# A change to a kernel

A Trainium2 kernel in raw Bass. Each change is traced through the code before it is run; then its result is given, and at the end why.

## The inputs

From the reference program:

~~~python
kernel_name = 'mk_adaln_ffn_d1_seqx_r8_f12fe8'
~~~

The reference program's inputs, by name, type and shape:

~~~text
x: float32 [4, 256, 128]
fside_16xSxS_0: float32 [16, 256, 256]
cond_64: float32 [4, 64]
mask_BxS_bk0: bool [4, 256]
L0_cond_g_in: float32 [128]
L0_cond_null_attn_bias: float32 [16]
L0_cond_Wq: float32 [128, 1024]
L0_cond_Wkv: float32 [128, 128]
L0_cond_Wo: float32 [1024, 128]
L0_cond_g_out: float32 [128]
L0_ffn_w_q: float32 [1024, 128]
L0_ffn_w_k: float32 [256, 128]
L0_ffn_w_v: float32 [256, 128]
L0_ffn_w_o: float32 [128, 1024]
L0_ffn_g1: float32 [128]
L0_ffn_g2: float32 [128]
L0_ffn_w_gate: float32 [8, 128]
L0_ffn_w1: float32 [8, 448, 128]
L0_ffn_w3: float32 [8, 448, 128]
L0_ffn_w2: float32 [8, 128, 448]
~~~

## The kernel

This version passes the check below. Parts that the changes do not touch are left out, as marked.

~~~python
from contextlib import ExitStack
import numpy as np
import concourse.bass as bass
from concourse import mybir
F32 = mybir.dt.float32
F32R = mybir.dt.float32r
BF16 = mybir.dt.bfloat16
U8 = mybir.dt.uint8
ALU = mybir.AluOpType
ACT = mybir.ActivationFunctionType
AX = mybir.AxisListType
P = 128
# ... lines 13 to 16 left out
def build(nc, x, bias, cond, mask, g_in, null_bias, Wq, Wkv, Wo, g_out, w_q, w_k, w_v, w_o,
          g1, g2, w_gate, w1, w3, w2, rope_tok, rope_feat, out, dbg=None):
    B, N, D = x.shape
    T = B * N // P
    NT = B * N
    DH = cond.shape[1]
    HA = bias.shape[0]
    PAIRS_A = HA // 2
    HB = w_q.shape[0] // D
    KVH = w_k.shape[0] // D
# ... lines 27 to 32 left out
    WG0 = T * E
    assert (B, N, D, DH) == (4, 256, P, 64) and FG == 7 and 2 * TAIL == P
    ctx = ExitStack()
    with ctx:
# ... lines 37 to 44 left out
        gout_b = sb("gout_b", [P, D])
        nk_b = sb("nk_b", [P, DH])
        vn_b = sb("vn_b", [P, DH])
        vn_c = sb("vn_c", [P, 1])
        nb_b = sb("nb_b", [P, HA])
        mask_u = sb("mask_u", [P, B, N], U8)
        x_sb = sb("x_sb", [P, T, D])
        xh = sb("xh", [P, T, D])
        xnT = sb("xnT", [P, NT])
        stats = sb("stats", [P, T, 6])
        mv = sb("mv", [P, T, 2])
        rstd = sb("rstd", [P, T])
        minus_half = sb("minus_half", [P, T])
        wkv_sb = sb("wkv_sb", [P, 2 * DH])
# ... lines 59 to 63 left out
        v_sb = sb("v_sb", [P, T, DH])
        wq_full = sb("wq_full", [P, HA * DH])
        u_sb = sb("u_sb", [P, HA])
        snull = sb("snull", [P, T, HA])
# ... lines 68 to 78 left out
        y_sb = sb("y_sb", [P, T, D])
        ssq = sb("ssq", [P, T])
# ... lines 81 to 94 left out
        kv_sb = sb("kv_sb", [P, T, 2 * KVH, D])
        k_rot = sb("k_rot", [P, T, KVH, D])
# ... lines 97 to 106 left out
        lg = sb("lg", [P, T, E])
        lgm = sb("lgm", [P, T])
        gates = px[0][:].rearrange("p k c -> p (k c)")
        above = gates[:, 0:512].rearrange("p (t e f) -> p t e f", t=T, e=E)
        equal = gates[:, 512:1024].rearrange("p (t e f) -> p t e f", t=T, e=E)
        below = sb("below", [P, E, E])
        rank = sb("rank", [P, T, E])
        rw = sb("rw", [P, T, E])
        rsm = sb("rsm", [P, T])
        hx = wq_full[:].rearrange("p (t d) -> p t d", t=T)
# ... lines 117 to 134 left out
        def ev(name):
            if name not in sems:
                sems[name] = sem(name)
            return sems[name]
        s_x, s_small, s_wkv, s_wqf, s_wo, s_mask = (sem(n) for n in
# ... lines 140 to 182 left out
            b = (0, 4, 4, 6)[order(kv, half)]
            return ps[:, b:b + 2, :].rearrange("p b (t g c) -> p (b t) g c", t=2, g=2)
        def key_bank(o):
            return 7 if o else 0
        def q_bank(f, k):
            return ((6, 7), (6, 2), (2, 4), (5, 4))[f][k] if f < 4 else 7
        W_KINDS = ((0, HB), (HB, 2 * KVH), (HB + 2 * KVH, HB))
        W_SLOTS = (tuple(range(3, 13)) + (14,), (13, 15) + tuple(range(16, 23)) + (24, 26),
                   (23, 25) + tuple(range(27, 35)) + (36,))
        W_ORDER = sorted((slot, kind, step) for kind in range(3) for step, slot in enumerate(W_SLOTS[kind]))
        W_PLACE = {(kind, step): n for n, (_, kind, step) in enumerate(W_ORDER)}
        def positive(n):
            return not isinstance(n, int) or n > 0
        def load13(eng, n):
            for j, w in enumerate((w1, w3)):
                both = w[bass.ts(n, 2)]
                whole = both[:, 0:FULL * P, :].rearrange("e (c p) d -> p e c d", p=P)
                for e in range(2):
                    eng.dma_start(w13[n][:, j * FG + 4 * e:j * FG + 4 * e + FULL, :], whole[:, e]).then_inc(ev(f"w13_in_{n}"), 16)
                    eng.dma_start(w13[n][e * TAIL:(e + 1) * TAIL, j * FG + FULL, :], both[e, FULL * P:FFN, :]).then_inc(ev(f"w13_in_{n}"), 16)
        def load2(eng, n):
            src = w2[bass.ts(n, 2)].rearrange("e (r a) f -> (e r) (a f)", a=2)
            eng.dma_start(w2_at[n % 2], src).then_inc(ev(f"w2_in_{n}"), 16)
        LOADS_13 = 8 * 16
        @block.sync
# ... lines 208 to 214 stand in the diff
                sp.dma_start(mask_u[DH * h:DH * h + 1], mask.partition_broadcast(1)).then_inc(s_mask, 16)
            for n, (dst, src) in enumerate([
                    (wraw[:, 0:HB, :], w_q.rearrange("(h p) d -> p h d", p=P)),
                    (wraw[:, HB:HB + KVH, :], w_k.rearrange("(h p) d -> p h d", p=P)),
                    (wraw[:, HB + KVH:HB + 2 * KVH, :], w_v.rearrange("(h p) d -> p h d", p=P)),
                    (wraw[:, HB + 2 * KVH:GB, :], w_o.rearrange("p (h d) -> p h d", d=D)),
                    (g1_c[:], g1.rearrange("(d o) -> d o", o=1)),
                    (g2_c[:], g2.rearrange("(d o) -> d o", o=1)),
                    (cs_tok[:], rope_tok.rearrange("(i p) a d -> p i a d", p=P)),
                    (cs_feat[:], rope_feat),
# ... lines 225 to 230 stand in the diff
            sp.dma_start(sq_swap[half:P, :], q_stat[0:half, 2, 0:HB]).then_inc(ev("scales_swapped"), 16)
            sp.wait_ge(ev("wo_turned"), 1)
            load13(sp, 0)
            sp.wait_ge(ev("k_turned"), KVH * 2)
            load2(sp, 0)
            sp.wait_ge(ev("ints13"), 1)
            load13(sp, 1)
            sp.wait_ge(ev("mixed_b"), UNITS_B)
            load2(sp, 1)
            load13(sp, 2)
            sp.wait_ge(ev("w2_turned"), 2)
            load2(sp, 2)
            sp.wait_ge(ev("ints13"), 2)
            load13(sp, 3)
            sp.wait_ge(ev("w2_turned"), 4)
            load2(sp, 3)
            tiles_of_out = out.rearrange("b (i p) d -> p (b i) d", p=P)
            for h in range(2):
                half = slice(h * (T // 2), (h + 1) * (T // 2))
                sp.wait_ge(ev("added_1"), E - 1 + h)
                sp.dma_start(tiles_of_out[:, half, :], hx[:, half, :]).then_inc(s_out, 16)
            sp.wait_ge(s_out, 32)
        @block.gpsimd
        def _(pool):
            pool.memset(masked[:], 0.0).then_inc(ev("mask_zeroed"), 1)
# ... lines 256 to 272 left out
            def inverse_root(dst, mean, n):
                pool.tensor_scalar(dst, mean, EPS, None, ALU.add).then_inc(ev("eps_added"), 1)
                roots[0] += 1
                pool.wait_ge(ev("eps_added"), roots[0])
                return pool.tensor_tensor(dst, dst, minus_half[:, 0:n], ALU.pow)
            def root_of_variance(half):
                hs = slice(half * 4, half * 4 + 4)
                pool.wait_ge(ev("ln2_stats"), half + 1)
                inverse_root(rstd[:, hs], mv[:, hs, 1], 4).then_inc(ev("ln2_root"), 1)
            def root_of_squares(name, half):
                hs = slice(half * 4, half * 4 + 4)
                pool.wait_ge(ev(name + "_sum"), half + 1)
                inverse_root(rstd[:, hs], ssq[:, hs], 4).then_inc(ev(name + "_root"), 1)
            for half in range(2):
                hs = slice(half * 4, half * 4 + 4)
                pool.wait_ge(s_dve0, 8 * half + 8)
                inverse_root(rstd[:, hs], mv[:, hs, 1], 4).then_inc(ev("rstd_ready"), 1)
            def mask_bias(hp, i):
# ... lines 291 to 294 left out
                pool.tensor_tensor(b, b, causal[:].unsqueeze(1).to_broadcast([P, 2, P]), ALU.add).then_inc(ev(f"bias{i}_masked"), 1)
# ... lines 296 to 314 left out
            def rope_sum(p, hd):
# ... lines 316 to 319 left out
                pool.tensor_tensor(qrT[p % 3][:, hd, :], qa[f % 2][:], qb[f % 2][:], ALU.add).then_inc(ev("q_summed"), 1)
# ... lines 321 to 333 left out
            def key_products(kv, half):
                pool.wait_ge(ev("k_dequantised"), order(kv, half) + 1)
                h = D // 2
                ts = slice(half * 4, half * 4 + 4)
# ... lines 338 to 348 left out
            def key_sum(kv, half):
                ts = slice(half * 4, half * 4 + 4)
# ... lines 351 to 353 left out
                pool.tensor_tensor(kr, kr, r, ALU.add).then_inc(ev("k_ready"), 1)
            def split(name, half, done):
                pool.wait_ge(ev(name), half * 2 + 2)
                cols = slice(half * HALF, (half + 1) * HALF)
                pool.tensor_tensor(x_lo[:, cols], xnT[:, cols], x_hi[:, cols].bitcast(F32), ALU.subtract).then_inc(ev(done), 1)
            root_of_variance(0)
            root_of_squares("rms1", 0)
            root_of_variance(1)
            split("xn1_ready", 0, "x_split")
            root_of_squares("rms1", 1)
            pool.wait_ge(ev("rms1_scaled"), 8)
            rope_sum(0, 0)
            pool.wait_ge(ev("kv_ints"), 1)
            rope_sum(0, 1)
            key_products(0, 0)
            key_sum(0, 0)
            rope_sum(1, 0)
            rope_sum(1, 1)
            for n in range(UNITS_B):
                if n:
                    normalise_b(n - 1)
                if n // 2 + 2 < 2 * PAIRS_B:
                    rope_sum(n // 2 + 2, n % 2)
                if n == 0:
                    split("xn1_ready", 1, "x_split")
                if n in (2, 6, 10):
                    keys = {2: (1, 0), 6: (0, 1), 10: (1, 1)}[n]
                    key_products(*keys)
                    key_sum(*keys)
                if n == 11:
                    scale13(0)
# ... lines 385 to 393 stand in the diff
            for n in range(2, E // 2):
                scale2(n)
# ... lines 396 to 412 stand in the diff
            for half in range(2):
                act.wait_ge(s_pe0, 4 * half + 4)
                act.activation(xnT[:, half * HALF:(half + 1) * HALF], ps[:, half, :], ACT.Copy,
                               scale=gin_c[:, 0:1]).then_inc(s_act0, 1)
            def exps(hp, u):
                i, bh, W = unit(u)
                act.wait_ge(s_max, hp * 4 + u + 1)
                for k in range(4):
                    ins = act.activation(px[u][:, k, 0:W + 1], px[u][:, k, 0:W + 1], ACT.Exp, bias=negm[u][:, k:k + 1], scale=-1.0,
                                         accum_out=sums[u][:, k:k + 1])
                ins.then_inc(s_exp, 1)
            def turned_copy(hp, u):
                act.wait_ge(s_turn, hp * 4 + u + 1)
                if not (hp * 4 + u < 2):
                    act.wait_ge(s_pv, hp * 4 + u - 1)
                act.activation(pt[u % 2][:, 0:4, :], ps[:, 4, :].rearrange("p (k c) -> p k c", k=4), ACT.Copy).then_inc(s_pta, 1)
            def mix_copy(hp, u):
                i, bh, W = unit(u)
                if not bh and not alone(hp, u):
                    return
                act.wait_ge(s_pv, hp * 4 + u + 1)
                n = 1 if alone(hp, u) else 2
                first = 2 * bh if alone(hp, u) else 0
                dst = oT[:, hp, :].rearrange("p (b i c) -> p b i c", b=B, i=2)[:, first:first + 2 * n, i, :]
                act.activation(dst, ps[:, 6, first * P:(first + 2 * n) * P].rearrange("p (b c) -> p b c", c=P), ACT.Identity,
                               bias=vn_c[:, 0:1]).then_inc(s_oev, 1)
# ... lines 439 to 443 left out
            def load_bias(hp, i):
                src = bias[bass.ts(hp, 2), i * P:(i + 1) * P, 0:(i + 1) * P].rearrange("h q k -> q h k")
                act.dma_start(bias_sb[i][:], src).then_inc(s_bias1 if i else s_bias0, 16)
# ... lines 447 to 456 left out
                act.wait_ge(ev("w_chain"), len(W_ORDER))
                g = HB + (hp - 5) * 4 + u
                act.activation(wraw[:, g, :], wraw[:, g, :], ACT.Copy, scale=q_stat[:, 2, g:g + 1]).then_inc(ev("w_dequantised"), 1)
            def pair(hp, last=False):
                for u in range(4):
                    after(mix_copy, hp, u, 4)
                    after(turned_copy_a, hp, u, 3)
                    if u == 3 and not last:
                        q_copy(hp + 1, 0)
                    after(exps, hp, u, 1)
                    scale_weights(hp * 4 + u)
                    if 5 <= hp < 5 + (GB - HB) // 4:
                        dequantise_b(hp, u)
                    if u == 0 and hp:
                        load_bias(hp, 0)
                    if last:
                        continue
                    if u == 2:
                        load_bias(hp + 1, 1)
                    if u == 3:
                        q_copy(hp + 1, 1)
            def turned_copy_a(hp, u):
                if u < 2:
                    turned_copy(hp, u)
            q_copy(0, 0)
# ... lines 482 to 487 stand in the diff
            pair(PAIRS_A - 1, last=True)
            exps(PAIRS_A - 1, 3)
            mix_copy(PAIRS_A - 1, 0)
            for u in range(1, 4):
                turned_copy_a(PAIRS_A - 1, u)
                mix_copy(PAIRS_A - 1, u)
            halves = [slice(4 * h, 4 * h + 4) for h in range(2)]
            def square_sums(name, half):
                act.wait_ge(ev(name + "_y"), half + 1)
                for t in range(4 * half, 4 * half + 4):
                    ins = act.activation(squares[:, t * D:(t + 1) * D], y_sb[:, t, :], ACT.Square, scale=float(D) ** -0.5,
                                         accum_out=ssq[:, t:t + 1])
                ins.then_inc(ev(name + "_sum"), 1)
            def transposed_copy(half, bank, gain, done):
                cols = slice(half * HALF, (half + 1) * HALF)
                for dst in (xnT, x_hi):
                    act.activation(dst[:, cols], ps[:, bank, :], ACT.Copy, scale=gain[:, 0:1]).then_inc(ev(done), 1)
            act.wait_ge(ev("wq_turned"), 1)
            turned = ps[:, 4, :].bitcast(BF16).rearrange("p (h c) -> p h c", h=HB)
            act.activation(wqT[:], turned, ACT.Copy).then_inc(ev("wqT_ready"), 1)
            half = P // 2
            act.activation(wqrT[:, :, 0:half], turned[:, :, half:P], ACT.Copy).then_inc(ev("wqT_ready"), 1)
            act.activation(wqrT[:, :, half:P], turned[:, :, 0:half], ACT.Copy).then_inc(ev("wqT_ready"), 1)
            act.wait_ge(ev("wkv_turned"), 1)
            act.activation(wkvT[:], ps[:, 5, :], ACT.Copy).then_inc(ev("wkvT_ready"), 1)
# ... lines 513 to 518 left out
            def scale_kv(kv, half):
                act.wait_ge(ev("kv_inverse"), order(kv, half) + 1)
                for t in range(4):
                    for g in range(2):
                        dst = kv_sb[:, half * 4 + t, g * KVH + kv, :]
                        src = kv_psum(kv, half)[:, t, g, :] if order(kv, half) == 0 else dst
                        ins = act.activation(dst, src, ACT.Copy, scale=kv_stat[:, 3, kv, half, t * 2 + g:t * 2 + g + 1])
                ins.then_inc(ev("kv_scaled"), 1)
            def dequantise_kv(kv, half):
                act.wait_ge(ev("kv_ints"), order(kv, half) + 1)
                for g in range(2):
                    for t in range(4):
                        dst = kv_sb[:, half * 4 + t, g * KVH + kv, :]
                        ins = act.activation(dst, dst, ACT.Copy, scale=kv_stat[:, 2, kv, half, t * 2 + g:t * 2 + g + 1])
                    ins.then_inc(ev(("k_dequantised", "v_dequantised")[g]), 1)
# ... lines 534 to 544 left out
            scale_kv(0, 0)
            copy_kv(0, 1)
            dequantise_kv(0, 0)
            copy_kv(1, 1)
            copy_keys(0, 0)
            scale_kv(1, 0)
            def exps_b(n):
                i, half, hp, W, u = unit_b(n)
                act.wait_ge(ev("max_b"), n + 1)
                if n >= 4:
                    act.wait_ge(ev("turned_b"), n - 3)
                for k in range(4):
                    src = ps[:, k // 2, (k % 2) * W:(k % 2 + 1) * W] if i else ps[:, 2, k * W:(k + 1) * W]
                    ins = act.activation(px[u][:, k, 0:W], src, ACT.Exp, bias=negm[u][:, k:k + 1],
                                         accum_out=sums[u][:, k:k + 1])
                ins.then_inc(ev("exp_b"), 1)
            def turned_copy_b(n):
                if 4 in banks_b(n):
                    act.wait_ge(ev("turned_b"), n + 1)
                    if n >= 2:
                        act.wait_ge(ev("mixed_b"), n - 1)
                    act.activation(pt[n % 2][:, 0:4, :], ps[:, 4, :].rearrange("p (k c) -> p k c", k=4), ACT.Copy).then_inc(ev("copied_act_b"), 1)
            def mix_copy_b(n):
                i, half, hp, W, u = unit_b(n)
                act.wait_ge(ev("mixed_b"), n + 1)
                for hd in range(2):
                    dst = oT[:, 2 * hp + hd, :].rearrange("p (b i c) -> p b i c", b=B, i=2)[:, 2 * half:2 * half + 2, i, :]
                    ins = act.activation(dst, ps[:, 6, hd * 2 * P:(hd + 1) * 2 * P].rearrange("p (b c) -> p b c", b=2), ACT.Copy)
                ins.then_inc(ev("mix_copied_b"), 1)
            for n in range(UNITS_B):
                if n >= 3:
# ... lines 576 to 587 stand in the diff
            exps_b(last)
            mix_copy_b(last - 3)
            turned_copy_b(last - 2)
            square_sums("rms2", 0)
            mix_copy_b(last - 2)
            turned_copy_b(last - 1)
            mix_copy_b(last - 1)
            act.wait_ge(ev("wg_turned"), 1)
            act.activation(wgT[:], ps[:, 7, WG0:WG0 + E], ACT.Copy).then_inc(ev("wgT_ready"), 1)
            act.wait_ge(ev("rms2_turned"), 1)
            transposed_copy(0, 0, g2_c, "hn_ready")
            mix_copy_b(last)
            def copy13(n, part):
                act.wait_ge(ev("w13_turned"), 2 * n + part + 1)
                act.activation(w13T[n % 2][part], ps[:, 4 + part, :].bitcast(BF16)[:, 0:FG * P].rearrange("p (g c) -> p g c", c=P),
                               ACT.Copy).then_inc(ev("w13T_ready"), 1)
            def dequantise2(n, groups):
                if groups[0] == 0:
                    act.wait_ge(ev("ints2"), n + 1)
                for g in groups:
                    ins = act.activation(w2r[n][:, g, :], w2r[n][:, g, :], ACT.Copy, scale=st[n % 2][:, 2, 2 * FG + g:2 * FG + g + 1])
                if groups[-1] == FG - 1:
                    ins.then_inc(ev("w2_dequantised"), 1)
            def copy2(n, part):
                act.wait_ge(ev("w2_turned"), 2 * n + part + 1)
                natural = w2T[n % 2].rearrange("p c (r a) -> p c a r", a=2)
                if part == 0:
                    src = ps[:, 4, :].rearrange("p (c a e r) -> p e c a r", c=2, a=2, e=2)
                    for e in range(2):
                        ins = act.activation(natural[:, 4 * e:4 * e + 2], src[:, e], ACT.Copy)
                else:
                    src = ps[:, 5, 0:2 * P].rearrange("p (a e r) -> p e a r", a=2, e=2)
                    act.activation(natural[:, 2:FG:4], src, ACT.Copy)
# ... lines 621 to 665 left out
        def _(dve):
# ... lines 667 to 670 left out
            for half in range(2):
                if half:
                    dve.wait_ge(ev("second_half_of_x"), 16)
                else:
                    dve.wait_ge(s_x, 16)
                for t in range(half * 4, half * 4 + 4):
                    m0(dve.bn_stats(stats[:, t, :], x_sb[:, t, :]))
                for t in range(half * 4, half * 4 + 4):
                    dve.wait_ge(s_dve0, half * 4 + t + 1)
                    m0(dve.bn_aggr(mv[:, t, :], stats[:, t, :]))
            dve.wait_ge(s_wkv, 16)
            m0(dve.tensor_copy(wkk[:, 0:DH], wkv_sb[:, 0:DH]))
            m0(dve.tensor_copy(wkk[:, DH:P], wkv_sb[:, 0:DH]))
            for half in range(2):
                dve.wait_ge(ev("rstd_ready"), half + 1)
                for t in range(half * 4, half * 4 + 4):
                    m0(dve.tensor_scalar(xh[:, t, :], x_sb[:, t, :], mv[:, t, 0:1], rstd[:, t:t + 1], ALU.subtract, ALU.mult))
            dve.wait_ge(ev("null_key_in"), 16)
            dve.wait_ge(s_wqf, 16)
            prod = oT[:, 0, :]
            m0(dve.tensor_tensor(prod.rearrange("p (h c) -> p h c", h=HA), wq_full[:].rearrange("p (h c) -> p h c", h=HA),
                                 nk_b[:].unsqueeze(1).to_broadcast([P, HA, DH]), ALU.mult))
            dve.wait_ge(s_dve0, 27)
            m0(dve.tensor_reduce(u_sb[:], prod.rearrange("p (h c) -> p h c", h=HA), AX.X, ALU.add))
            dve.wait_ge(s_mask, 32)
            dve.wait_ge(ev("mask_zeroed"), 2)
            for h in range(2):
# ... lines 698 to 704 stand in the diff
            dve.wait_ge(s_dve0, 31)
            def values():
                dve.wait_ge(s_pe0, 13)
                m0(dve.tensor_tensor(v_sb[:], ps[:, 4:6, :].rearrange("p b (t c) -> p (b t) c", c=P)[:, :, DH:P],
                                     vn_b[:].unsqueeze(1).to_broadcast([P, T, DH]), ALU.subtract))
            def null_scores(hp, i, bh):
                return snull[:].rearrange("p (b i) h -> p b i h", i=2)[:, 2 * bh:2 * bh + 2, i, bass.ts(hp, 2)]
            def add(hp, u):
                i, bh, W = unit(u)
                if hp:
                    dve.wait_ge(s_turn, hp * 4 + u - 3)
                dve.tensor_reduce(px[u][:, :, W].rearrange("p (h b) -> p b h", b=2), null_scores(hp, i, bh).unsqueeze(3), AX.X, ALU.max)
                dve.wait_ge(s_scored, hp * 4 + u + 1)
                dve.wait_ge(ev(f"bias{i}_masked"), hp + 1)
                k = u % 2
                for hd in range(2):
                    for b2 in range(2):
                        n = 2 * hd + b2
                        ins = dve.tensor_tensor_reduce(px[u][:, n, 0:W], ps[:, 2 * k + hd, b2 * W:(b2 + 1) * W], bias_sb[i][:, hd, :],
                                                       -1.0, -MASKED, ALU.add, ALU.min, lowest[u][:, n:n + 1])
                ins.then_inc(s_added, 1)
            def rowmax(hp, u):
                i, bh, W = unit(u)
                dve.wait_ge(s_added, hp * 4 + u + 1)
                dve.tensor_tensor(negm[u][:].rearrange("p (h b) -> p b h", b=2), lowest[u][:].rearrange("p (h b) -> p b h", b=2),
                                  null_scores(hp, i, bh), ALU.min).then_inc(s_max, 1)
# ... lines 731 to 740 left out
            def pair(hp, last=False):
                for u in range(4):
                    after(turned_copy, hp, u, 3)
                    weight_step(hp * 8 + 2 * u)
                    add(hp, u)
# ... lines 746 to 750 left out
            def levels(st, done, count, step):
# ... lines 752 to 756 left out
                step(dve.tensor_scalar(st(4), st(4), MAGIC, MAGIC, ALU.add, ALU.min))
                step(dve.tensor_scalar(st(4), st(4), MAGIC - QMAX, None, ALU.max))
                return dve.tensor_scalar(st(5), st(4), -MAGIC, QMAX, ALU.add, ALU.add)
            def weight_step(slot):
# ... lines 761 to 766 left out
                at = slice(first_group, first_group + n)
                dst = wraw[:, at, :] if kind else wint[:]
# ... lines 769 to 789 left out
                elif i == 6:
                    ins = dve.tensor_scalar(first, first, MAGIC, MAGIC, ALU.add, ALU.min)
                elif i == 7:
                    ins = dve.tensor_scalar(first, first, MAGIC - QMAX, None, ALU.max)
                elif i == 8:
                    ins = dve.tensor_scalar(last, first, -MAGIC, QMAX, ALU.add, ALU.add)
                elif i == 9:
                    dve.wait_ge(ev("w_scaled"), sum(k[1] for k in W_KINDS[:kind + 1]) // 4)
                    ins = dve.scalar_tensor_tensor(out=w, in0=w, scalar=MAGIC, in1=wide(first), op0=ALU.add, op1=ALU.max)
                else:
                    ins = dve.scalar_tensor_tensor(out=dst, in0=w, scalar=-MAGIC, in1=wide(last), op0=ALU.add, op1=ALU.min)
# ... lines 801 to 813 left out
            def normalise_rms(name, half):
                dve.wait_ge(ev(name + "_root"), half + 1)
                hs = slice(half * 4, half * 4 + 4)
                for t in range(half * 4, half * 4 + 4):
                    dve.tensor_scalar(xh[:, t, :], y_sb[:, t, :], rstd[:, t:t + 1], None, ALU.mult).then_inc(ev(name + "_scaled"), 1)
# ... lines 819 to 824 left out
                    return a.rearrange("p (t g) -> p t g", g=2).unsqueeze(3).to_broadcast([P, 4, 2, D]) if wide else a
                return st
            def kv_max(kv, half, step):
                o = order(kv, half)
                if o:
                    dve.wait_ge(ev("kv_copied"), o)
                else:
                    dve.wait_ge(ev("kv_product"), 1)
                src = kvf(kv, half) if o else kv_psum(kv, half)
                dve.tensor_reduce(kv_st(kv, half)(0).rearrange("p (t g) -> p t g", g=2), src, AX.X, ALU.max)
            def kv_min(kv, half, step):
                src = kvf(kv, half) if order(kv, half) else kv_psum(kv, half)
                step(dve.tensor_reduce(kv_st(kv, half)(1).rearrange("p (t g) -> p t g", g=2), src, AX.X, ALU.min))
                levels(kv_st(kv, half), ev("kv_inverse"), order(kv, half) + 1, step)
            def output_psum(t):
                return ps[:, 7, t * P:(t + 1) * P] if t < T // 2 else ps[:, t // 2, (t % 2) * P:(t % 2 + 1) * P]
            def normalise_output(half):
                hs = slice(half * 4, half * 4 + 4)
                for t in range(half * 4, half * 4 + 4):
                    dve.wait_ge(s_wod, max(4, t // 2 * 2 + 2))
                    src = output_psum(t)
                    link(dve.bn_stats(stats[:, t, :], src))
                    ins = dve.bn_aggr(mv[:, t, :], stats[:, t, :])
                ins.then_inc(ev("ln2_stats"), 1)
                dve.wait_ge(ev("ln2_root"), half + 1)
                for t in range(half * 4, half * 4 + 4):
# ... lines 851 to 856 stand in the diff
                dve.wait_ge(ev("kv_scaled"), order(kv, half) + 1)
                w = kvf(kv, half)
                step(dve.scalar_tensor_tensor(out=w, in0=w, scalar=MAGIC, in1=kv_st(kv, half, True)(4), op0=ALU.add, op1=ALU.max))
            def kv_ints(kv, half, step):
                w = kvf(kv, half)
                dve.scalar_tensor_tensor(out=w, in0=w, scalar=-MAGIC, in1=kv_st(kv, half, True)(5),
                                         op0=ALU.add, op1=ALU.min).then_inc(ev("kv_ints"), 1)
            def rope_q(p, hd, k):
                f = p * 2 + hd
                h = 2 * (p % PAIRS_B) + hd
                dst, scale = ((qa, q_stat[:, 2, h:h + 1]), (qb, sq_swap[:, h:h + 1]))[k]
                dve.wait_ge(ev("q_product_b"), 2 * f + k + 1)
                if f >= 2:
                    dve.wait_ge(ev("q_summed"), f - 1)
                if f == 0 and k:
                    dve.wait_ge(ev("scales_swapped"), 32)
                bank = q_bank(f, k)
                dve.scalar_tensor_tensor(out=dst[f % 2][:].rearrange("p (b c) -> p b c", b=2),
                                         in0=ps[:, bank, :].rearrange("p (b c) -> p b c", b=2), scalar=scale,
                                         in1=cs_feat[:, k, :].unsqueeze(1).to_broadcast([P, 2, N]),
                                         op0=ALU.mult, op1=ALU.mult).then_inc(ev("q_rotated"), 1)
            def rowmax_b(n):
                i, half, hp, W, u = unit_b(n)
                dve.wait_ge(ev("scored_b"), n + 1)
                if i:
                    src = ps[:, 0:2, :].rearrange("p h (b c) -> p h b c", b=2)
                else:
                    src = ps[:, 2, :].rearrange("p (h b c) -> p h b c", h=2, b=2)
                dve.tensor_reduce(negm[u][:].rearrange("p (h b) -> p h b", h=2), src,
# ... lines 886 to 906 left out
            def max2(n):
                dve.wait_ge(ev(f"w2_in_{n}"), 16)
                dve.tensor_reduce(st[n % 2][:, 0, 2 * FG:3 * FG], w2r[n], AX.X, ALU.max)
            def min2(n):
                link(dve.tensor_reduce(st[n % 2][:, 1, 2 * FG:3 * FG], w2r[n], AX.X, ALU.min))
            def levels_c(n, groups):
# ... lines 913 to 922 left out
                link(dve.tensor_scalar(row(4), row(4), MAGIC, MAGIC, ALU.add, ALU.min))
                link(dve.tensor_scalar(row(4), row(4), MAGIC - QMAX, None, ALU.max))
                dve.tensor_scalar(row(5), row(4), -MAGIC, QMAX, ALU.add, ALU.add).then_inc(ev("levels"), 1)
            def low13(n):
                dve.wait_ge(ev("scaled13"), n + 1)
                link(dve.scalar_tensor_tensor(out=w13[n], in0=w13[n], scalar=MAGIC, in1=wide13(n, 4), op0=ALU.add, op1=ALU.max))
            def ints13(n):
# ... lines 930 to 932 left out
                dve.scalar_tensor_tensor(out=i13[:], in0=w13[n], scalar=-MAGIC, in1=wide13(n, 5),
                                         op0=ALU.add, op1=ALU.min).then_inc(ev("ints13"), 1)
            def low2(n):
                dve.wait_ge(ev("scaled2"), n + 1)
                link(dve.scalar_tensor_tensor(out=w2r[n], in0=w2r[n], scalar=MAGIC, in1=wide2(n, 4), op0=ALU.add, op1=ALU.max))
            def ints2(n):
                dve.wait_ge(ev("levels"), n + 2)
                dve.scalar_tensor_tensor(out=w2r[n], in0=w2r[n], scalar=-MAGIC, in1=wide2(n, 5),
                                         op0=ALU.add, op1=ALU.min).then_inc(ev("ints2"), 1)
            normalise_output(0)
            normalise_rms("rms1", 0)
            normalise_output(1)
            kv_max(0, 0, link)
            rope_q(0, 0, 0)
            rope_q(0, 0, 1)
            normalise_rms("rms1", 1)
            kv_min(0, 0, link)
            rope_q(0, 1, 0)
            rope_q(0, 1, 1)
            kv_low(0, 0, link)
            kv_ints(0, 0, link)
            for hd in range(2):
                for k in range(2):
                    rope_q(1, hd, k)
            kv_max(1, 0, link)
            kv_min(1, 0, link)
            def add_o(half, bank):
# ... lines 960 to 967 stand in the diff
                more = n // 2 + 2 < 2 * PAIRS_B
                if more:
                    rope_q(n // 2 + 2, n % 2, 0)
                rowmax_b(n)
                if more:
                    rope_q(n // 2 + 2, n % 2, 1)
                if n:
                    invert_b(n - 1)
                for work, a, b in between.get(n, []):
                    work(a, b, link)
                if n == 10:
                    max13(0)
                if n == 11:
# ... lines 981 to 991 stand in the diff
            last = UNITS_B - 1
            invert_b(last)
            add_o(0, 3)
            turned_copy_b(last - 2)
            turned_copy_b(last - 1)
            normalise_rms("rms2", 0)
            turned_copy_b(last)
            low2(0)
            ints2(0)
            def route(half, part):
                hs = slice(half * 4, half * 4 + 4)
                l, g, r = lg[:, hs, :], rw[:, hs, :], rank[:, hs, :]
                over, tied = above[:, hs], equal[:, hs]
                if part == 0:
                    dve.wait_ge(ev("logits"), half + 1)
                    dve.tensor_copy(l, ps[:, 7 - 3 * half, 0:4 * E].rearrange("p (t e) -> p t e", e=E)).then_inc(ev("logits_copied"), 1)
                    dve.wait_ge(ev("logits_copied"), half + 1)
                    link(dve.tensor_reduce(lgm[:, hs], l, AX.X, ALU.max, negate=True))
                    dve.tensor_tensor(l, l, lgm[:, hs].unsqueeze(2).to_broadcast([P, 4, E]), ALU.add).then_inc(ev("logits_shifted"), 1)
                if part == 1:
                    dve.wait_ge(ev("gates_exp"), half + 1)
                    dve.wait_ge(ev("b_const"), 2)
                    mine = l.unsqueeze(3).to_broadcast([P, 4, E, E])
                    other = l.unsqueeze(2).to_broadcast([P, 4, E, E])
                    dve.tensor_tensor(over, other, mine, ALU.is_gt)
                    link(dve.tensor_tensor(tied, other, mine, ALU.is_equal))
                    link(dve.tensor_tensor(tied, tied, below[:].unsqueeze(1).to_broadcast([P, 4, E, E]), ALU.mult))
                    link(dve.tensor_tensor(over, over, tied, ALU.add))
                    link(dve.tensor_reduce(r, over, AX.X, ALU.add))
                if part == 2:
                    link(dve.scalar_tensor_tensor(out=g, in0=r, scalar=2.0, in1=l, op0=ALU.is_lt, op1=ALU.mult))
                    link(dve.tensor_reduce(rsm[:, hs], g, AX.X, ALU.add))
                    link(dve.reciprocal(rsm[:, hs], rsm[:, hs]))
                    link(dve.tensor_tensor(g, g, rsm[:, hs].unsqueeze(2).to_broadcast([P, 4, E]), ALU.mult))
            route(0, 0)
            max13(1)
            route(0, 1)
            route(0, 2)
            min13(1)
            add_o(1, 6)
            def scale_up(n):
                s = n % FG
                dve.wait_ge(ev("up_product"), n + 1)
                dve.wait_ge(ev("gate_ready"), n + 1)
                if n >= NBUF:
                    dve.wait_ge(ev("down"), n - NBUF + 1)
                dve.scalar_tensor_tensor(out=up[n % NBUF], in0=ps[:, 2 * (n % 2) + 1, :],
                                         scalar=st[n // (2 * FG) % 2][:, 2, FG + s:FG + s + 1], in1=gate[n % NBUF],
                                         op0=ALU.mult, op1=ALU.mult).then_inc(ev("up_ready"), 1)
# ... lines 1041 to 1047 stand in the diff
                    dve.wait_ge(ev("added_1"), first - 1)
                dve.wait_ge(ev("down"), first * FG + (FG if e else FULL + 1))
                for t in range(4):
                    tile = half * 4 + t
                    ins = dve.scalar_tensor_tensor(out=hx[:, tile, :], in0=ps[:, 6 + e, t * P:(t + 1) * P],
                                                   scalar=rw[:, tile, 2 * q + e:2 * q + e + 1], in1=hx[:, tile, :],
                                                   op0=ALU.mult, op1=ALU.add)
                ins.then_inc(ev(f"added_{e}"), 1)
            for q in range(E // 2):
                late = 3 if q == 0 else 2
                for i in range(2 * FG):
                    scale_up(q * 2 * FG + i)
                    if q == 0 and i == 0:
                        max2(1)
                    if q == 0 and i == 1:
                        min2(1)
                        normalise_rms("rms2", 1)
                    if q == 0 and i in (5, 7):
                        route(1, i // 2 - 2)
                    if q == 0 and i == 8:
                        route(1, 2)
                    if q and i == 0:
                        add_expert(q - 1, 1, 0)
                    if q and i == 2:
                        add_expert(q - 1, 1, 1)
                    if i == 6:
# ... lines 1074 to 1076 left out
                    if q + 1 < E // 2:
                        if i == (1 if q == 0 else 0):
                            levels_c(q + 1, slice(0, 3 * FG))
# ... lines 1080 to 1087 left out
                    if q + 2 < E // 2:
# ... lines 1089 to 1092 left out
                        if i == (13 if q == 0 else 11):
                            max2(q + 2)
# ... lines 1095 to 1099 left out
        def _(pe):
            pe.wait_ge(s_ident, 2)
            for t in range(T):
# ... lines 1103 to 1110 left out
            def scores(hp, u):
# ... lines 1112 to 1116 left out
                for hd in range(2):
                    r = slice(hd * DH, (hd + 1) * DH)
# ... lines 1119 to 1121 left out
                for b2 in range(2):
                    for hd in range(2):
                        r = slice(hd * DH, (hd + 1) * DH)
# ... lines 1125 to 1146 left out
            def mix(hp, u):
# ... lines 1148 to 1155 left out
                for b2 in range(2):
                    for jt in range(i + 1):
                        for hd in range(2):
                            t = 2 * (2 * bh + b2) + jt
                            at = 2 * bh + b2
                            ins = pe.matmul(ps[hd * DH:(hd + 1) * DH, 6, at * P:(at + 1) * P], v_sb[:, t, :],
# ... lines 1162 to 1179 left out
            def early_output(t, pairs):
                for hp in pairs:
                    if t == 0 and hp == 0:
                        pe.wait_ge(s_wo, 16)
                        pe.wait_ge(s_qev, PAIRS_A * 2)
                        z = slice(32, 64)
# ... lines 1186 to 1191 left out
            def values():
                pe.wait_ge(s_wkv, 16)
                for t in range(T):
# ... lines 1195 to 1207 left out
            for t in range(T):
# ... lines 1209 to 1238 left out
            for t in range(T // 2, T):
# ... lines 1240 to 1259 left out
            def queries_b(p, hd, k):
# ... lines 1261 to 1268 left out
                cols, w = slice(half * HALF, (half + 1) * HALF), (wqT, wqrT)[k]
# ... lines 1270 to 1395 left out
            def turn2(n, part):
# ... lines 1397 to 1403 left out
                if part:
                    for a in range(2):
                        for e in range(2):
                            r = slice(e * TAIL, (e + 1) * TAIL)
# ... lines 1408 to 1415 left out
            def hidden(n):
                q, half, s = n // (2 * FG), n // FG % 2, n % FG
                cols = slice(half * HALF, (half + 1) * HALF)
# ... lines 1419 to 1432 left out
            def down(n):
# ... lines 1434 to 1437 left out
                if n == 0:
                    pe.wait_ge(ev("rms2_y"), 2)
# ... lines 1440 to 1447 left out
                for t in range(4):
                    cols = slice(t * P, (t + 1) * P)
# ... lines 1450 to 1452 left out
                    elif s == FULL:
                        for e in range(2):
                            r = slice(e * TAIL, (e + 1) * TAIL)
# ... lines 1456 to 1466 left out
            for t in range(4, T):
# ... lines 1468 to 1522 left out
~~~

## The check

Each version is built for the chip and then run in the instruction-level simulator with its race detector on. The run must end, and the outputs must be finite and agree with the reference within bounds. A version can fail by a data race, a semaphore race, a deadlock, NaN or inf, wrong values, a read of memory that it has not written, or a refusal by the build. The simulator fills memory that was never written with NaN and refuses most reads of bytes that still belong to an earlier tile.

## Change 1, to the kernel above

~~~diff
--- before.py
+++ after.py
@@ -208,7 +208,6 @@
         def _(sp):
             tiles_of_x = x.rearrange("b (i p) d -> p (b i) d", p=P)
             sp.dma_start(x_sb[:, 0:T // 2, :], tiles_of_x[:, 0:T // 2, :]).then_inc(s_x, 16)
-            sp.dma_start(x_sb[:, T // 2:T, :], tiles_of_x[:, T // 2:T, :]).then_inc(ev("second_half_of_x"), 16)
             sp.dma_start(wkv_sb[:], Wkv).then_inc(s_wkv, 16)
             sp.dma_start(wq_full[:], Wq).then_inc(s_wqf, 16)
             for h in range(2):
@@ -225,6 +224,10 @@
                     (wg[:], w_gate)]):
                 sp.dma_start(dst, src).then_inc(ev("b_in"), 16)
             sp.dma_start(wo_sb[:], Wo.rearrange("(c p) d -> p c d", p=P)).then_inc(s_wo, 16)
+            for dst, src in ((vn_c[0:DH, :], cond[1].rearrange("(d o) -> d o", o=1)),
+                             (vn_c[DH:P, :], cond[1].rearrange("(d o) -> d o", o=1)),
+                             (gout_b[:], g_out.partition_broadcast(P))):
+                sp.dma_start(dst, src).then_inc(ev("late_small_in"), 16)
             sp.wait_ge(ev("w_chain"), W_PLACE[0, 3] + 1)
             half = P // 2
             sp.dma_start(sq_swap[0:half, :], q_stat[half:P, 2, 0:HB]).then_inc(ev("scales_swapped"), 16)
@@ -385,9 +388,14 @@
             normalise_b(UNITS_B - 1)
             root_of_squares("rms2", 0)
             scale2(0)
+            def residual(half):
+                hs = slice(half * 4, half * 4 + 4)
+                pool.wait_ge(ev("rms2_y"), half + 1)
+                pool.tensor_tensor(hx[:, hs, :], y_sb[:, hs, :], x_sb[:, hs, :], ALU.add).then_inc(ev("hx_ready"), 1)
             split("hn_ready", 0, "hn_split")
+            residual(0)
+            residual(1)
             root_of_squares("rms2", 1)
-            pool.tensor_tensor(hx, y_sb[:], x_sb[:], ALU.add).then_inc(ev("hx_ready"), 1)
             scale2(1)
             scale13(1)
             split("hn_ready", 1, "hn_split")
@@ -396,17 +404,15 @@
                 scale13(n)
         @block.scalar
         def _(act):
+            act.dma_start(x_sb[:, T // 2:T, :], x.rearrange("b (i p) d -> p (b i) d", p=P)[:, T // 2:T, :]).then_inc(ev("second_half_of_x"), 16)
             act.dma_start(gin_c[:], g_in.rearrange("(d o) -> d o", o=1)).then_inc(ev("gain_in"), 16)
             act.dma_start(nk_b[:], cond[0].partition_broadcast(P)).then_inc(ev("null_key_in"), 16)
+            for dst, src in ((nb_b[:], null_bias.partition_broadcast(P)),
+                             (vn_b[:], cond[1].partition_broadcast(P))):
+                act.dma_start(dst, src).then_inc(s_small, 16)
             for i in (1, 0):
                 act.dma_start(bias_sb[i][:], bias[0:2, i * P:(i + 1) * P, 0:(i + 1) * P].rearrange("h q k -> q h k")).then_inc(
                     s_bias1 if i else s_bias0, 16)
-            for dst, src in ((nb_b[:], null_bias.partition_broadcast(P)),
-                             (vn_b[:], cond[1].partition_broadcast(P)),
-                             (vn_c[0:DH, :], cond[1].rearrange("(d o) -> d o", o=1)),
-                             (vn_c[DH:P, :], cond[1].rearrange("(d o) -> d o", o=1)),
-                             (gout_b[:], g_out.partition_broadcast(P))):
-                act.dma_start(dst, src).then_inc(s_small, 16)
             act.wait_ge(s_ident, 1)
             act.activation(warm[:], identf[:, 0:1], ACT.Exp)
             act.wait_ge(ev("gain_in"), 16)
@@ -482,6 +488,7 @@
             act.wait_ge(s_pe0, 10)
             act.activation(keys, ps[:, 2:4, :].rearrange("p b c -> p (b c)"), ACT.Copy, scale=float(DH) ** -0.5).then_inc(s_act0, 1)
             q_copy(0, 1)
+            act.wait_ge(ev("late_small_in"), 48)
             pair(0)
             for hp in range(1, PAIRS_A - 1):
                 pair(hp)
@@ -576,12 +583,12 @@
                     turned_copy_b(n - 3)
                 if n >= 4:
                     mix_copy_b(n - 4)
-                if n in (3, 7):
-                    scale_kv(n // 7, 1)
                 if n:
                     exps_b(n - 1)
-                if n in (1, 5, 9):
-                    dequantise_kv(*{1: (1, 0), 5: (0, 1), 9: (1, 1)}[n])
+                if n in (4, 8):
+                    scale_kv(n // 8, 1)
+                if n in (2, 6, 10):
+                    dequantise_kv(*{2: (1, 0), 6: (0, 1), 10: (1, 1)}[n])
                 if n in (3, 7, 11):
                     copy_keys(*{3: (1, 0), 7: (0, 1), 11: (1, 1)}[n])
             last = UNITS_B - 1
@@ -698,7 +705,7 @@
                 r = slice(DH * h, DH * h + 1)
                 m0(dve.tensor_scalar(masked[r, :], mask_u[r].rearrange("p b n -> p (b n)"), -1.0, -MASKED, ALU.add, ALU.mult))
             dve.wait_ge(s_pe0, 11)
-            dve.wait_ge(s_small, 16 * 5)
+            dve.wait_ge(s_small, 16 * 2)
             m0(dve.scalar_tensor_tensor(out=snull[:], in0=ps[:, 6, 0:T * HA].rearrange("p (t h) -> p t h", h=HA),
                                         scalar=-float(DH) ** -0.5, in1=nb_b[:].unsqueeze(1).to_broadcast([P, T, HA]),
                                         op0=ALU.mult, op1=ALU.subtract))
@@ -851,6 +858,7 @@
                     src = output_psum(t)
                     ins = dve.tensor_scalar(xh[:, t, :], src, mv[:, t, 0:1], rstd[:, t:t + 1], ALU.subtract, ALU.mult)
                 link(ins)
+                dve.wait_ge(ev("late_small_in"), 48)
                 dve.tensor_tensor(y_sb[:, hs, :], xh[:, hs, :], gout_b[:].unsqueeze(1).to_broadcast([P, 4, D]),
                                   ALU.mult).then_inc(ev("rms1_y"), 1)
             def kv_low(kv, half, step):
@@ -960,8 +968,8 @@
                 dve.wait_ge(ev("o_product"), half * 4 + 4)
                 y = y_sb[:, half * 4:half * 4 + 4, :]
                 dve.tensor_tensor(y, ps[:, bank, :].rearrange("p (t d) -> p t d", d=D), y, ALU.add).then_inc(ev("rms2_y"), 1)
-            between = {0: [(kv_low, 1, 0), (kv_ints, 1, 0)], 1: [(kv_max, 0, 1)], 2: [(kv_min, 0, 1)], 3: [(kv_low, 0, 1)], 4: [(kv_ints, 0, 1)],
-                       5: [(kv_max, 1, 1)], 6: [(kv_min, 1, 1)], 7: [(kv_low, 1, 1)], 8: [(kv_ints, 1, 1)]}
+            between = {0: [(kv_low, 1, 0)], 1: [(kv_ints, 1, 0)], 2: [(kv_max, 0, 1)], 3: [(kv_min, 0, 1)], 5: [(kv_low, 0, 1), (kv_ints, 0, 1)],
+                       6: [(kv_max, 1, 1)], 7: [(kv_min, 1, 1)], 9: [(kv_low, 1, 1), (kv_ints, 1, 1)]}
             for n in range(UNITS_B):
                 if n >= 3:
                     turned_copy_b(n - 3)
@@ -981,11 +989,11 @@
                     min13(0)
                     levels_c(0, slice(0, 2 * FG))
                 if n == 12:
+                    max2(0)
+                if n == 13:
                     low13(0)
-                if n == 13:
+                if n == 14:
                     ints13(0)
-                if n == 14:
-                    max2(0)
                 if n == 15:
                     min2(0)
                     levels_c(0, slice(2 * FG, 3 * FG))
@@ -1041,7 +1049,7 @@
             def add_expert(q, half, e):
                 first = q * 2 + half
                 if q == 0 and e == 0:
-                    dve.wait_ge(ev("hx_ready"), 1)
+                    dve.wait_ge(ev("hx_ready"), 2)
                 if e:
                     dve.wait_ge(ev("added_0"), first + 1)
                 elif q:
~~~

### Trace

1. Hunks in order.
- SP: the load of `x_sb[:, T//2:T]` (sem `second_half_of_x`) leaves SP. Three loads join after `wo_sb`: both halves of `vn_c`, and `gout_b`, on new sem `late_small_in`.
- Pool: the single `hx` add becomes `residual(0)` and `residual(1)`, placed before `root_of_squares("rms2", 1)`. `hx_ready` now ends at 2.
- ACT head: it issues the x load first. `nb_b` and `vn_b` stay on `s_small`, ahead of the bias loads, and the other three loads are removed.
- ACT: a `late_small_in` 48 wait is added before `pair(0)`.
- ACT B loop: `scale_kv` moves to n = 4, 8 after `exps_b`, and `dequantise_kv` to n = 2, 6, 10.
- DVE: the `s_small` wait drops to 32, a `late_small_in` 48 wait joins `normalise_output`, `between` is redrawn, `max2(0)`/`low13(0)`/`ints13(0)` move to n = 12/13/14, and the `hx_ready` wait becomes 2.

2. Small loads. `s_small` gets two increments of 16, so 32 is the full count. No partial sum of other DMAs can meet it. After that wait DVE reads `nb_b` for `snull`, and later reads `vn_b` in `values()`. `late_small_in` gets 3 × 16 = 48, and both waiters ask for 48. The Trainium skill's DMA page says only the full increment means the data landed, and that holds for both semaphores.

3. Who reads `vn_c` and `gout_b`? `mix_copy` on ACT uses `bias=vn_c[:, 0:1]`; every call is inside or after `pair(0)`, behind `act.wait_ge(ev("late_small_in"), 48)`. When not alone, its bh = 1 call covers both halves with `n = 2, first = 0`, so no DVE counterpart is implied. `gout_b` is read in `normalise_output` right after DVE's own wait. Could the ACT wait hang? SP reaches the three loads with no wait printed before them; its first is `w_chain`, which comes after. No cycle.

4. The x load. Destination and source slices are the old ones, with `x.rearrange` written in place of `tiles_of_x`. The DMA is plain with no cast, which is legal from ACT. DVE still does `dve.wait_ge(ev("second_half_of_x"), 16)` before half 1. ACT issues it first, before any wait. Bias loads only come later in the same queue, with their own counts unchanged.

5. `residual`. Does `residual(0)` read `y_sb` before it is final? `add_o(0, 3)` writes tiles 0..3 and increments `rms2_y` to 1; the wait is for 1. `add_o(1, 6)` writes tiles 4..7 and makes it 2; `residual(1)` waits for 2. While `residual(0)` runs, DVE may write tiles 4..7, which are disjoint. ACT's `square_sums` only reads `y_sb`. `x_sb` is ordered through DVE, which waited for both loads before it could reach `rms2_y`. All operands are in SBUF, so Pool may use them.

6. Can Pool hang in `residual(1)`? `add_o(1, 6)` follows `route(0, 0..2)`, `max13(1)` and `min13(1)`. The earlier `low2(0)` needs `scaled2` 1, from `scale2(0)`, already issued on Pool. `logits` 1 needs at most the half-0 split, also before. The old next step, `root_of_squares("rms2", 1)`, waited on sums which themselves follow `rms2_y` 2, so Pool reached no later work before that point in the old order either. The wait adds no cycle.

7. Who else uses the bytes of `hx`? It is `wq_full`; its users include DVE's `prod` product in phase A and presumably PE. The first write is now possible after `rms2_y` 1 instead of `rms2_sum` 2. The declaration of `squares` is left out, so whether it shares those bytes cannot be read here; this stays a residual risk. The consumer, `add_expert`, waits `hx_ready` 2, and its two increments come from one engine. Final stores wait `added_1`, after the experts.

8. B loop, kv chain. The PSUM table and the calls give order (0,0), (1,0), (0,1), (1,1) = 0..3. With HB = 8 (1024 bf16 columns in bank 4) and KVH = 2, keys of order 1, 2, 3 look due near units 4, 8, 12.
- Order 1: DVE low at n = 0, needing `kv_scaled` 2, which ACT gives before the loop. Ints at n = 1. ACT dequantises at n = 2 after `exps_b(1)`, which needs `max_b` 2 from DVE n = 1. Pool `key_products(1, 0)` at n = 2 waits `k_dequantised` 2: met. ACT `copy_keys(1, 0)` at n = 3.
- Order 2: max n = 2, min n = 3 gives `kv_inverse` 3. ACT n = 4: `exps_b(3)` needs `max_b` 4 (DVE n = 3), then `scale_kv(4 // 8 = 0, 1)`. DVE n = 5: `kv_low` waits `kv_scaled` 3, then ints. ACT n = 6 dequantises; Pool n = 6 and `copy_keys` n = 7 follow.
- Order 3: max n = 6, min n = 7, ACT n = 8 `scale_kv(1, 1)`, DVE n = 9, ACT n = 10, Pool n = 10, `copy_keys` n = 11.

9. Does the one-step delay close a cycle through PE? Pool at n = 6 already needs DVE's `rope_q(5, 0, 1)`, after `rowmax_b(6)`, so PE must issue score 6 before turning that key. The new chain needs `exps_b(5)` and ACT's `mix_copy_b(2)`, hence `mixed_b` 3. PE's loop is left out; ACT's `copy_keys` at n = 7 already follows `mix_copy_b(3)`, so early mixing is presupposed. Nothing printed contradicts it.

10. Are `kv_low` and `kv_ints` in one iteration safe? `kv_low` goes through `step` = `link`, and the same adjacent pair already runs for (0, 0) before the loop. The Trainium skill warns that the DRAIN does not make a same-engine read-after-write safe, so this needs the wait in `link`; its body is left out, but the printed uses depend on it as one. `between.get(n, [])` handles the missing 4 and 8.

11. `max2(0)` at n = 12 waits `w2_in_0`. SP issues `load2(sp, 0)` after `k_turned` 4. Order-3 keys are turned and copied before scores of unit 12, and DVE has already passed `rowmax_b(12)`. SP's preceding `wo_turned` and `load13(sp, 0)` were needed by `max13(0)` at n = 10. No dependence on DVE n ≥ 12 is seen. The write goes to stat columns 2·FG..3·FG, apart from the 0..2·FG columns of `levels_c` at n = 11. `min2(0)` at 15 still follows `max2(0)`, and its link precedes the levels.

12. `low13(0)` at 13 waits `scaled13` 1 from Pool n = 11. `ints13(0)` at 14 precedes the end of the loop. ACT's `copy13` takes banks 4 and 5 after its B loop, and bank 4 carries B's turned tiles until then, so PE's w13 turns plausibly come after all scores. SP's `ints13` 1 wait is only later. The number of `levels` increments and their order are unchanged.

13. Weighing. No printed line gives a failure. The riskiest new access is Pool's earlier write of `hx`; `pool.wait_ge(ev("rms2_y"), half + 1)` closes its reads, and `dve.wait_ge(ev("hx_ready"), 2)` its consumer. What remains is a hidden alias of `squares` or a PE-loop cycle. A pass is expected.

Verdict before the run: it passes the check (chance of passing: 83 in 100).

### Result

The version passed the check. It also gave the right result on a Trainium2 chip.

## Why change 1 passed

A near version failed with a data race:

~~~text
RaceCondition: Single-core race (core 0)
READ(vn_c) without proper synchronization with prior op WRITE(vn_c) that updates late_small_in to 16, but this READ only waited on late_small_in >= 0. The prior op is SDMA packets on HWDGE queue of SP (qSPDynamicHW) engines 0,1,2,3,4,5,6,7,8,9,10,11,12,13,14,15 (#15 on engine 0).
Prior Instruction I-67 :  SP DMACopy out=[dt.float32@vn_c_set:[[1, 64], [1, 1]]] in=[dt.float32@in_cond_64_set+64:[[1, 64], [1, 1]]] queue=qSPDynamicHW mode=Copy oob_is_err=True cce_op=AluOpType.bypass single_packet=False ant_dge_precooked=False  update:S[late_small_in]+=16
[cut]
~~~

From that version to this one:

~~~diff
--- before.py
+++ after.py
@@ -489,4 +489,5 @@
             act.activation(keys, ps[:, 2:4, :].rearrange("p b c -> p (b c)"), ACT.Copy, scale=float(DH) ** -0.5).then_inc(s_act0, 1)
             q_copy(0, 1)
+            act.wait_ge(ev("late_small_in"), 48)
             pair(0)
             for hp in range(1, PAIRS_A - 1):
@@ -858,4 +859,5 @@
                     ins = dve.tensor_scalar(xh[:, t, :], src, mv[:, t, 0:1], rstd[:, t:t + 1], ALU.subtract, ALU.mult)
                 link(ins)
+                dve.wait_ge(ev("late_small_in"), 48)
                 dve.tensor_tensor(y_sb[:, hs, :], xh[:, hs, :], gout_b[:].unsqueeze(1).to_broadcast([P, 4, D]),
                                   ALU.mult).then_inc(ev("rms1_y"), 1)
~~~

The easiest place to break was the small constants. `vn_c` and `gout_b` move from ACT's `s_small` group to SP, behind the `b_in` and `wo_sb` loads, on `late_small_in`. In the old kernel `dve.wait_ge(s_small, 16 * 5)` stood before `snull`. ACT's `mix_copy` likely inherited that order, since `exps` waits on `s_max` and DVE raises that after reading `null_scores`. The new wait, `16 * 2`, covers only `nb_b` and `vn_b`.

The near version lacked both new waits. Its message says a READ of `vn_c` waited only on `late_small_in >= 0`, against the 64-row DMA I-67 that brings the semaphore to 16. The reading instruction is cut. The only printed reader is `bias=vn_c[:, 0:1]` in `mix_copy`, so that is the likely one. `act.wait_ge(ev("late_small_in"), 48)` before `pair(0)` precedes every `mix_copy`, and the DVE twin precedes the `gout_b` read. A `gout_b` race without its wait is not shown by the message.

The deciding rule comes from the DMA skill page: only the full increment means that the data landed. Three loads of 16 make 48, and every printed waiter asks for 48. SP reaches these loads with no printed wait, so the waits close no cycle.

The trace in hindsight. Step 3 decided it: it placed every `mix_copy` behind the ACT wait and the `gout_b` read behind the DVE wait. Step 13 ranks `hx` as riskiest, although the near run broke at `vn_c`. Step 7 is false in "The first write is now possible after `rms2_y` 1": `residual(0)` also stands behind `split("hn_ready", 0, "hn_split")`, which waits `hn_ready` 2. Steps 7, 8, 9, 10, 11 and 12 leaned on left-out lines or guesses: the place of `squares`, PE's loop, the body of `link`, and the times of key and weight turns. The pass settles for this build that no hang or checker-visible race arose there; the clean chip run adds a right result.

To carry over. When loads move to another queue and semaphore and an old wait's count is lowered, list every reader of each moved buffer, including those on engines ordered only through the old wait, and find a wait for the new semaphore's full count before each first read.
